# A change to a kernel

A Trainium2 kernel in Tile. Each change is traced through the code before it is run; then its result is given, and at the end why.

## The inputs

From the reference program:

~~~python
kernel_name = 'mk_conv_preact_d4_conv_nhwc192_1dd14b'
~~~

The reference program's inputs, by name, type and shape:

~~~text
x: float32 [8, 56, 56, 192]
L0_conv_p_w: float32 [576, 192]
L0_conv_p_b: float32 [576]
L0_conv_q_w: float32 [576, 192]
L0_conv_q_b: float32 [576]
L0_conv_v_w: float32 [576, 192]
L0_conv_v_b: float32 [576]
L0_conv_o_w: float32 [192, 576]
L0_conv_o_b: float32 [192]
L0_conv_slope: float32 [1, 576]
L0_conv_t1_w0: float32 [32, 1]
L0_conv_t1_b0: float32 [32]
L0_conv_t1_ws: float32 [3, 32, 32]
L0_conv_t1_bs: float32 [3, 32]
L0_conv_t1_wo: float32 [576, 32]
L0_conv_t1_bo: float32 [576]
L0_conv_t2_w0: float32 [32, 1]
L0_conv_t2_b0: float32 [32]
L0_conv_t2_ws: float32 [3, 32, 32]
L0_conv_t2_bs: float32 [3, 32]
L0_conv_t2_wo: float32 [576, 32]
L0_conv_t2_bo: float32 [576]
L1_conv_gamma: float32 [192]
L1_conv_beta: float32 [192]
L1_conv_w_qkv: float32 [192, 576]
L1_conv_b_qkv: float32 [576]
L1_conv_rel_table: float32 [169, 6]
L1_conv_w_proj: float32 [192, 192]
L1_conv_b_proj: float32 [192]
L1_conv_mask_matrix: float32 [64, 49, 49]
L2_conv_W_in: float32 [192, 384]
L2_conv_b_in: float32 [384]
L2_conv_conv_w: float32 [384, 1, 3, 3]
L2_conv_ln_g: float32 [384]
L2_conv_ln_b: float32 [384]
L2_conv_W_out: float32 [384, 192]
L2_conv_b_out: float32 [192]
L3_conv_dw_kernel: float32 [7, 7, 1, 192]
L3_conv_dw_bias: float32 [192]
L3_conv_ln_gamma: float32 [192]
L3_conv_ln_beta: float32 [192]
L3_conv_w0: float32 [192, 768]
L3_conv_b0: float32 [768]
L3_conv_w1: float32 [768, 192]
L3_conv_b1: float32 [192]
L3_conv_gamma: float32 [192]
~~~

## The kernel

This version passes the check below. Parts that the changes do not touch are left out, as marked.

~~~python
from contextlib import ExitStack
import numpy as np
import concourse.bass as bass
import concourse.tile as tile
from concourse import mybir
from concourse.masks import make_identity
from concourse._compat import with_exitstack
F32 = mybir.dt.float32
AF = mybir.ActivationFunctionType
ALU = mybir.AluOpType
AX = mybir.AxisListType
PSUM = bass.MemoryType.PSUM
# ... lines 13 to 19 stand in the diff
DCH = [(0, 128), (128, 128), (256, 128), (384, 128), (512, 64)]
NSUB = D1 // 64
PASSES = [((0, 1), (0, 1, 2, 3)), ((2, 3), (4, 5, 6, 7)), ((4,), (8,))]
# ... lines 23 to 28 stand in the diff
_CHANNELS = {
    "x": -1, "L0_conv_p_w": 1, "L0_conv_q_w": 1, "L0_conv_v_w": 1, "L0_conv_o_w": 0, "L0_conv_o_b": 0,
    "L1_conv_gamma": 0, "L1_conv_beta": 0, "L1_conv_w_qkv": 0, "L1_conv_w_proj": 1, "L1_conv_b_proj": 0,
    "L2_conv_W_in": 0, "L2_conv_W_out": 1, "L2_conv_b_out": 0,
    "L3_conv_dw_kernel": -1, "L3_conv_dw_bias": 0, "L3_conv_ln_gamma": 0, "L3_conv_ln_beta": 0,
# ... lines 34 to 36 left out
C2 = 384
EXP = 768
NPAIR = H // 2
NB = NPAIR + 3
WS = 64
QR = 56 * 64
OP = 2 * WS
BAND = 4 * OP
BL = BAND + OP
CG = 16
# ... lines 47 to 50 left out
NH = NT // 2
NTH = NH // TT
PH = NPAIR // 2
QT = [(h0, k, min(4, (28 - h0) // 2)) for h0 in range(0, 28, 8) for k in range(min(4, (28 - h0) // 2))]
QROW = {28 * s + h0 + nk * r + k: 28 * s + h0 + 2 * k + r for s in range(2) for h0, k, nk in QT for r in range(2)}
# ... lines 56 to 62 stand in the diff
VOFF = {}
NV = 0
for _n, _k in _VECS:
    VOFF[_n] = NV
    NV += _k
# ... lines 68 to 72 left out
def kernel_body(ctx: ExitStack, tc: tile.TileContext, a: dict, out: bass.AP):
    nc = tc.nc
    nimg = a["x"].shape[0]
    const = ctx.enter_context(tc.tile_pool(name="const", bufs=1))
    dram = ctx.enter_context(tc.tile_pool(name="dram", bufs=1, space=DRAM))
    def load_halves(pool, src, name):
        t = pool.tile([128, 3, NH], F32, name=name)
        for s in range(2):
            nc.sync.dma_start(
                t[64 * s:64 * s + 64], src.rearrange("(j p) n -> p j n", p=64)[:, :, s * NH:(s + 1) * NH]
            )
        return t
    def resident(name, eng=nc.sync, pool=const):
# ... lines 86 to 88 left out
    vecs = resident("vecs")
    gmath = resident("gmath")
    def vec(name, i=0, rows=128):
        o = VOFF[name] + i
        return vecs[0:rows, o:o + 1]
    ident = const.tile([128, 128], F32, name="ident")
    make_identity(nc, ident)
    eps5 = const.tile([128, 1], F32, name="eps5")
    nc.gpsimd.memset(eps5, 1e-5)
    eps6 = const.tile([128, 1], F32, name="eps6")
    nc.gpsimd.memset(eps6, 1e-6)
    lsb = const.tile([128, 3], F32, name="lsb")
# ... lines 101 to 126 left out
                ps = psum.tile([128, 512], F32, name=name, tag="mm", bufs=3)
# ... lines 128 to 146 left out
        for _ in steps:
# ... lines 148 to 151 left out
    def ln_var(st, nch, pool):
        P, _, n, _ = st.shape
        new = lambda name: pool.tile([P, 2, PH], F32, name=name)[:, :, 0:n]
# ... lines 155 to 162 left out
    def ln_rows(mean, var, eps, pool):
        P, _, n = var.shape
        new = lambda name: pool.tile([P, 2, PH], F32, name=name)[:, :, 0:n]
        rs, mr = new("ln_rs"), new("ln_mr")
        nc.scalar.activation(rs, var, AF.Sqrt, bias=eps[0:P])
# ... lines 168 to 172 left out
    def toeplitz_rows(psum, pool, rows):
# ... lines 174 to 200 left out
            nc.vector.tensor_scalar(h, pos, vec(m + "w0", 0, 32), vec(m + "b0", 0, 32), ALU.mult, ALU.add)
# ... lines 202 to 234 left out
        parts = [z[toep_row(0):].rearrange("(s k) n -> k s n", k=64) for z in (left, right)]
        def row(i, w0):
# ... lines 237 to 269 left out
        def add(g):
            bm = pool.tile([128, 3, 2, 2, 2, WN], F32, name="bmt", bufs=1)
            for h in range(HEADS):
                nc.vector.tensor_tensor(
                    bm[:, h % 3, h // 3], mks[g].rearrange("p (z y) m -> p y z m", z=2),
                    bt[:, h:h + 1].unsqueeze(1).to_broadcast([128, 2, 2, WN]), ALU.add,
                )
            nc.gpsimd.dma_start(bmask[g], bm.rearrange("p a b y z m -> p (a b y z m)"))
# ... lines 278 to 294 left out
        of = [psum.tile([128, 2, 512], F32, name=n, tag="qv")[:, 0, 0:1] for n in ("gh_m", )]
# ... lines 296 to 303 left out
        of.append(psum.tile([128, 2, 512], F32, name="gh_v", tag="qv")[:, 0, 0:1])
        nc.tensor.matmul(of[1], gmath, d, start=True, stop=True)
        nc.scalar.activation(sc, of[1], AF.Sqrt, bias=eps5)
# ... lines 307 to 379 left out
    def layer0_gate(g, o, x, xn, pool, psum, w_p, w_o, fresh):
        def project(t, u):
            c = 2 * g + u
            ps = psum.tile([128, 2, 512], F32, name="pj", bufs=1)
            for j in range(3):
                for s in range(2):
                    nc.tensor.matmul(
                        ps[:, s, 0:TT], w_p[64 * s:64 * s + 64, j, 128 * c:128 * c + 128],
                        xn[64 * s:64 * s + 64, j, bass.ts(t, TT)], start=(j == 0), stop=(j == 2),
                    )
            return ps
        def silu(u, ps, pp):
            nc.scalar.activation(pp[:, u], ps[:, :, 0:TT], AF.Silu, bias=vec("p_b", 2 * g + u))
        def turn(t, s, pp):
# ... lines 394 to 398 left out
            xs = pp[:, :, s].rearrange("p u (i w) -> p u i w", i=7)
            ot = ot.rearrange("p i (u w) -> p u i w", u=2)[:, :, 0:7, 0:W]
            nc.vector.tensor_tensor(xs, xs, ot, ALU.mult)
        def out(t, j, pp):
# ... lines 403 to 409 left out
            xs = x[:, j, bass.ts(t, TT)]
# ... lines 411 to 414 left out
        new = lambda: pool.tile([128, 2, 2, TT], F32, name="pp", bufs=1)
# ... lines 416 to 436 left out
    def layer0_gate_last(o, x, xn, pool, psum, w_p, w_o):
        c = 4
        d0, M = DCH[c]
        for t in range(0, NTH, 2):
# ... lines 441 to 459 left out
            for j in range(3):
                if j == 0:
                    ys = [psum.tile([128, TT], F32, name="y") for _ in range(2)]
                else:
                    both = psum.tile([128, 2, 512], F32, name="yl", tag=("pj", "ot")[j - 1], bufs=1)
# ... lines 465 to 471 left out
                if j == 0:
                    for u in range(2):
                        xs = x[:, j, bass.ts(t + u, TT)]
                        nc.vector.tensor_tensor(xs, xs, ys[u], ALU.add)
                else:
                    xs = x[:, j, t * TT:(t + 2) * TT].rearrange("p (u n) -> p u n", u=2)
# ... lines 478 to 481 left out
    def layer0_mix(pool, raws, psum, ops, w_p, w_o, loaded):
# ... lines 483 to 533 left out
        for _ in range(2):
# ... lines 535 to 539 left out
        for b in range(nimg):
            for p, (chunks, subs) in enumerate(PASSES):
# ... lines 542 to 552 left out
                if p == 2 and b + 1 < nimg:
                    x.append(load(b + 1))
                for i, at in enumerate(range(0, 64 // nu * len(subs), 8)):
                    layer0_products(ops[n % 2], nu, lcs[n], rcs[n])
                    part = 64 * (nu - 1) + W
                    if p < 2:
                        nc.scalar.copy(os[p][0:part, at:at + 8], ops[n % 2][0:part])
                    else:
                        nc.scalar.copy(
# ... lines 562 to 572 left out
                    elif p or i in (4, 5, 6, 7, 8, 9, 11, 12, 14):
# ... lines 574 to 583 left out
    def layer1_weights(pool, psum):
        w_qkv = resident("w_qkv", nc.gpsimd, pool)
        w_proj = resident("w_proj", nc.gpsimd, pool)
        ones2 = pool.tile([128, 128], F32, name="ones2", bufs=1)
        nc.gpsimd.memset(ones2, 0.0)
# ... lines 589 to 620 stand in the diff
            ps = psum.tile([128, 2, 512], F32, name="wmean", tag="qv")[:, 0, 0:C]
            for j in range(3):
                nc.tensor.matmul(ps, ones2, w_qkv[:, j, cs], start=(j == 0), stop=(j == 2))
            nc.vector.tensor_tensor(
                w_qkv[:, :, cs], w_qkv[:, :, cs], ps.unsqueeze(1).to_broadcast([128, 3, C]), ALU.subtract
            )
        nc.gpsimd.dma_start(wgd, w_qkv)
    def rolled(dram_image, tile_image, g, store, queues=(nc.sync,)):
        d = dram_image.rearrange("(j p) (h w) -> p j h w", p=64, w=W)
        g0 = 7 * g
        for s, rows in ((0, ((g0, g0 + 7),)), (1, ((21, 25), (25, 28)) if g == 3 else ((g0, g0 + 7),))):
            for h0, h1 in rows:
# ... lines 633 to 638 left out
    def in_slots(xr, at):
        v = xr[:, at:at + GW]
        dims = [list(d) for d in v.ap]
        return bass.AP(v.tensor, v.offset, [dims[0], [PW, 4], [64, 2], [1, WN]])
    def in_pairs(z):
        return z.rearrange("p (k z t) -> p k z t", z=2, t=WN)
    def layer1_norm(b, x, pool, psum, consts, first=False):
        ones32, sel = consts[4:]
        xr = pool.tile([128, XR], F32, name="xr")
        blocks = xr[:, 0:12 * GW].rearrange("p (g j n) -> p g j n", j=3, g=4)
        pads = xr[:, 0:12 * GW].rearrange("p (a n) -> p a n", n=PW)
        nc.gpsimd.memset(pads[:, :, WN:64], 0.0)
        nc.gpsimd.memset(xr[:, 12 * GW:], 0.0)
        rs = pool.tile([128, TT], F32, name="rs1", bufs=1)
        msq = pool.tile([128, TT], F32, name="msq", bufs=1)
        yield xr
        sc, sh = scsh1[:, 0, b:b + 1], scsh1[:, 1, b:b + 1]
        def windows(g):
            xg = x[:, :, 7 * g:7 * g + 7]
            copies = []
            for j in range(3):
                for z, nw in ((0, 4), (1, 3)):
                    dst = blocks[:, g, j].rearrange("p (k n) -> p k n", n=PW)[:, 0:nw, 64 * z:64 * z + WN]
                    src = xg[:, j, :, 3 + 28 * z:3 + 28 * z + 7 * nw].rearrange("p i (w j) -> p w i j", j=7)
# ... lines 663 to 673 left out
        def squares(g, sq):
            for z in range(2):
                src = blocks[:, g].rearrange("p c (k n) -> p c k n", n=PW)[:, :, :, 64 * z:64 * z + WN]
# ... lines 677 to 687 left out
        def scaled(g):
            bp = psum.tile([128, 512], F32, name="rstd", tag="mm", bufs=3)[:, 0:TT]
            nc.tensor.matmul(bp, sel[32 * g:32 * g + 32], rs[32 * g:32 * g + 32], start=True, stop=True)
            for z in range(2):
                xs = blocks[:, g].rearrange("p c (k n) -> p c k n", n=PW)[:, :, :, 64 * z:64 * z + WN]
                by = bp[:, 4 * WN * z:4 * WN * (z + 1)].rearrange("p (k t) -> p k t", t=WN)
                by = by.unsqueeze(1).to_broadcast([128, 3, 4, WN])
                nc.vector.tensor_tensor(xs, xs, by, ALU.mult)
        for g0, n in ((0, 1), (1, 1), (2, 2)) if first else ((0, 2), (2, 2)):
            sqs = []
            for g in range(g0, g0 + n):
                yield from windows(g)
                sqs.append(pool.tile([128, 2, 3, 4 * WN], F32, name="sq", bufs=2))
                yield from squares(g, sqs[-1])
            ps = psum.tile([128, 512], F32, name="stat", tag="mm", bufs=3)
            for j in range(3):
                for k in range(n):
                    nc.tensor.matmul(
                        in_pairs(ps[32 * k:32 * k + 32, 0:TT]), ones32, in_slots(xr, (3 * (g0 + k) + j) * GW),
# ... lines 707 to 712 left out
            rows = slice(64, 64 + 32 * n)
            for z in range(2):
                src = in_pairs(ps[0:32 * n, 0:TT])[:, :, z]
                nc.scalar.activation(
                    msq[rows, 4 * WN * z:4 * WN * (z + 1)].rearrange("p (k t) -> p k t", t=WN), src, AF.Square
                )
            to = slice(32 * g0, 32 * (g0 + n))
            nc.vector.tensor_tensor(rs[to], ps[rows, 0:TT], msq[rows], ALU.subtract)
            yield
            if first:
                yield from finish(to)
# ... lines 724 to 726 left out
        if first:
            return
        yield from finish(slice(0, 128))
        for g in range(4):
            scaled(g)
# ... lines 732 to 772 stand in the diff
            for y, hh, r, p, z in np.ndindex(2, 2, 3, 2, 2):
                at = WN * (2 * (2 * y + p) + z)
                nc.tensor.matmul(
                    S[64 * p:64 * p + WN, 8 * r + 4 * hh + 2 * y + z, 0:WN],
                    qk[s][32 * r:32 * r + 32, 0, hh, at:at + WN], qk[s][32 * r:32 * r + 32, 1, hh, at:at + WN],
                    start=True, stop=True,
                )
            ev = es[g % 2][s][:, :, 0:WN]
            nc.vector.tensor_tensor(ev, S[:, :, 0:WN], bm, ALU.add)
            mx = pool.tile([128, 24], F32, name="mx")
            nc.vector.tensor_reduce(mx, ev, AX.X, ALU.max)
            nc.gpsimd.tensor_tensor(ev, ev, mx.unsqueeze(2).to_broadcast([128, 24, WN]), ALU.subtract)
        def exponents(s):
            ev = es[g % 2][s][:, :, 0:WN]
            nc.scalar.activation(ev, ev, AF.Exp)
        def shares(s):
            ev = es[g % 2][s][:, :, 0:WN]
            sm = pool.tile([128, 24], F32, name="sm")
            nc.vector.tensor_reduce(sm, ev, AX.X, ALU.add)
            nc.vector.reciprocal(sm, sm)
# ... lines 793 to 805 stand in the diff
            for k in range(4):
                at = 8 * i + 2 * k
                nc.tensor.transpose(
                    tp[:, 128 * k:128 * k + 128], e[:, at:at + 2].rearrange("p a b -> p (a b)"), ident
                )
            dst = et[:, 4 * i:4 * i + 4].rearrange("p a b -> p (a b)")
            if i % 2 == 0:
                nc.scalar.copy(dst, tp)
            else:
# ... lines 815 to 854 stand in the diff
        nc.gpsimd.memset(x[0:64, :, 0], 0.0)
        nc.gpsimd.memset(x[64:128, :, R2 - 3:R2], 0.0)
        src = x2[b].rearrange("(j p) (h w) -> p j h w", p=64, w=W)
        queue.dma_start(x[0:64, :, 1:R2], src[:, :, 0:R2 - 1])
        queue.dma_start(x[64:128, :, 0:R2 - 3], src[:, :, R2 - 1:H])
        return x
    def layer2_scale(b, x, pool):
# ... lines 862 to 864 left out
        tc.keep_in_program_order(nc.vector.tensor_scalar(xn[:, :, :, 0:W], x, sc, sh, ALU.mult, ALU.add))
# ... lines 866 to 868 left out
    def layer2_in(b, xn, pool, psum, w_in, b_in, halfway):
        pt = pool.tile([128, C2, P2], F32, name="pt")
        nh = R2 // 2
        for i in range(nh):
            ns = 2 if i + nh < P2 else 1
            ps = psum.tile([128, 2, 512], F32, name="pin")
            for j in range(3):
                for s in range(ns):
                    nc.tensor.matmul(
                        ps[:, s, 0:C2], xn[64 * s:64 * s + 64, j, 2 * i:2 * i + 2].rearrange("p h w -> p (h w)"),
# ... lines 879 to 882 left out
            dst = bass.AP(pt.tensor, pt.offset + i, [dims[0], [nh, ns], [P2, C2]])
            nc.vector.tensor_tensor(dst, ps[:, 0:ns, 0:C2], b_in[:, v, 0:ns], ALU.add)
# ... lines 885 to 889 left out
        nc.sync.dma_start(pd[b][:, n:C2], pt[:, n:C2])
    def layer2_mix(first):
        band = a["band2"]
        with ExitStack() as st:
# ... lines 894 to 896 left out
            NG = nimg * NPAIR
# ... lines 898 to 901 left out
            def load(g):
                cs = slice(g * CG2, (g + 1) * CG2)
                wt = pool.tile([128, CG2, 256], F32, name="wt2")
                src = bass.AP(band.tensor, band.offset + g * CG2 * BL2, [[1, 128], [BL2, CG2], [1, 256]])
# ... lines 906 to 913 left out
            def front(c4, wt, zc):
                ps = psum.tile([128, 2, 512], F32, name="cv2")
                for i in range(4):
                    dst = ps[:, i // 2, NG * (i % 2):NG * (i % 2 + 1)].rearrange("p (b n) -> p b n", n=NPAIR)
# ... lines 918 to 922 left out
                loc, rows, sums = (
# ... lines 924 to 939 left out
            def back(c4, yc, loc, sums):
# ... lines 941 to 948 left out
                for i in range(2):
                    src = ps[:, i, 0:2 * NG].rearrange("p (c b n) -> p b c n", c=2, n=NPAIR)
                    dst = yc[:, :, c4 + 2 * i:c4 + 2 * i + 2]
# ... lines 952 to 984 left out
    def layer2_turned(k, s, yt, y, psum):
        nn = min(4, PH - 4 * k)
        for m in range(3):
# ... lines 988 to 990 left out
            nc.scalar.activation(
                y[:, m, s, 0:2 * W * nn], tp[:, 0:nn].rearrange("p i n -> p (i n)"), AF.Identity,
                bias=vec("be2", m), scale=vec("g2", m),
            )
    def layer2_out(k, j, y, x, psum, w_out):
        n0 = 4 * k
        nt = 2 * W * min(4, PH - n0)
        ps = psum.tile([128, 512], F32, name="po2")
# ... lines 999 to 1004 left out
        xs = x[:, j, 2 * W * n0:2 * W * n0 + nt]
        nc.vector.scalar_tensor_tensor(xs, ps[:, 0:nt], vec("b_out", j), xs, ALU.add, ALU.add)
    def layer3_in(b, x, zp, pool, psum):
# ... lines 1008 to 1026 left out
        for j in range(3):
# ... lines 1028 to 1030 left out
            for m0 in range(0, PH + 1, 4):
# ... lines 1032 to 1040 left out
                dst = zt[:, :, 1 + m0:1 + m0 + n2]
                dst = bass.AP(dst.tensor, dst.offset, [list(dst.ap[0]), [1, n2], [PH, 2], [NB, 64]])
# ... lines 1043 to 1047 left out
    def convolve(first, dwb):
        band = a["band"]
        with ExitStack() as st:
            pool = st.enter_context(tc.tile_pool(reuse_waits="tile", name="cv", bufs=2))
            psum = st.enter_context(tc.tile_pool(reuse_waits="tile", name="cvp", bufs=3, space=PSUM))
            for g in range(C // CG):
                cs = slice(g * CG, g * CG + CG)
                wt = pool.tile([OP, CG, BAND], F32, name="wt")
                src = bass.AP(band.tensor, band.offset + g * CG * BL, [[1, OP], [BL, CG], [1, BAND]])
# ... lines 1057 to 1064 left out
                for c4 in range(0, CG, 4):
                    ps = psum.tile([OP, 2, 512], F32, name="cps")
                    for i in range(4):
                        dst = ps[:, i // 2, 256 * (i % 2):256 * (i % 2) + nimg * NPAIR]
# ... lines 1069 to 1074 left out
                    for j in range(2):
                        src = ps[:, j].rearrange("p (i z) -> p i z", i=2)[:, :, 0:nimg * NPAIR]
                        src = src.rearrange("p i (b n) -> p b i n", n=NPAIR)
                        dst = yc[:, :, c4 + 2 * j:c4 + 2 * j + 2]
# ... lines 1079 to 1096 left out
    def layer3_norm(yl, pool, psum, dwb):
# ... lines 1098 to 1101 left out
        if not first:
# ... lines 1103 to 1107 left out
            rows = ln_var(in_halves(st), C, pool)
# ... lines 1109 to 1121 left out
        for i0 in range(0, PH + 4, 4):
# ... lines 1123 to 1129 left out
            if ready is not None:
                i1 = i0 - 4
                ni = min(4, PH - i1)
                for j in range(3):
# ... lines 1134 to 1138 left out
                    src = tp[:, 0:ni].rearrange("p i (s w) -> p i s w", s=2)
                    dims = [list(z) for z in src.ap]
                    src = bass.AP(
                        src.tensor, src.offset + OP - 1,
                        [dims[0], dims[1], [-dims[2][0], 2], [-dims[3][0], W]],
                    )
                    dst = y[:, j, 2 * W * i1:2 * W * (i1 + ni)].rearrange("p (i s w) -> p i s w", s=2, w=W)
                    nc.scalar.activation(dst, src, AF.Identity, bias=vec("be3", j), scale=vec("g3", j))
            ready = following
    def layer3_out(b, y, x, pool, psum, between):
        for t in range(NTH):
            ts = bass.ts(t, TT)
            hid = pool.tile([128, 6, 2, TT], F32, name="hid")
            for m in range(6):
                ps = psum.tile([128, 2, 512], F32, name="ph")
                for j in range(3):
                    for s in range(2):
                        nc.tensor.matmul(
                            ps[:, s, 0:TT], w0[64 * s:64 * s + 64, j, m * 128:(m + 1) * 128],
                            y[64 * s:64 * s + 64, j, ts], start=(j == 0), stop=(j == 2),
                        )
                nc.scalar.activation(hid[:, m], ps[:, :, 0:TT], AF.Gelu, bias=vec("b0", m))
                if m % 2:
                    between()
            for j in range(3):
                ps = psum.tile([128, TT], F32, name="po3")
                for m in range(6):
                    for s in range(2):
                        nc.tensor.matmul(
                            ps[64 * s:64 * s + 64], w1[:, m, 64 * j:64 * j + 64], hid[:, m, s],
# ... lines 1169 to 1171 left out
                nc.scalar.activation(z, ps, AF.Identity, bias=lsb[:, j:j + 1], scale=vec("ls", j))
                xs = x[:, j, ts]
                nc.vector.tensor_tensor(xs, xs, z, ALU.add)
            for s in range(2):
                o0 = s * NH + t * TT
                nc.sync.dma_start(
                    out[b].rearrange("(j p) n -> p j n", p=64)[:, :, o0:o0 + TT], x[64 * s:64 * s + 64, :, ts]
# ... lines 1179 to 1185 stand in the diff
        pool = st.enter_context(tc.tile_pool(reuse_waits="tile", name="qv", bufs=2))
        psum = st.enter_context(tc.tile_pool(reuse_waits="tile", name="qvp", bufs=4, space=PSUM))
        w_qv = resident("w_qv", nc.scalar, pool)
        b_qv = pool.tile([2 * W, 2, D1], F32, name="b_qv", bufs=1)
        nc.scalar.dma_start(b_qv.rearrange("p a d -> p (a d)"), a["b_qv"].partition_broadcast(2 * W))
        tz = st.enter_context(tc.tile_pool(reuse_waits="tile", name="tz", bufs=2))
        x = layer0_load(0, pool)
        rows, masks = [], []
        coefs, bias = toeplitz_rows(psum, tz, rows), build_bias_mask(psum, tz, masks)
# ... lines 1195 to 1199 left out
        next(bias)
        run(layer0_in(0, x, pool, psum))
        def pop(todo, n=1):
            for _ in range(min(n, len(todo))):
                todo.pop(0)()
        for b in range(nimg):
            between = {i: [lambda i=i: pop(rows, 1 if i % 4 else 0)] for i in range(2 * PH)}
            if b == 0:
                for i in range(2 * PH):
                    between[i].append(lambda: next(coefs, None))
            elif b == 1:
                between[13].append(lambda: next(bias, None))
                between[25].append(lambda: pop(masks))
            elif b == 2:
                for i in range(6):
                    between[4 * i + 1].append(lambda: next(centred, None))
            if b:
                between[19].append(lambda: pop(masks))
            ahead = iter(())
            if b + 1 < nimg:
                following = layer0_load(b + 1, pool)
                ahead = layer0_in(b + 1, following, pool, psum)
                for i in range(7, 2 * PH):
                    between[i].append(lambda: next(ahead, None))
# ... lines 1224 to 1228 left out
    with ExitStack() as st:
        pool = st.enter_context(tc.tile_pool(reuse_waits="tile", name="mix", bufs=2))
        psum = st.enter_context(tc.tile_pool(reuse_waits="tile", name="mixp", bufs=2, space=PSUM))
# ... lines 1232 to 1237 left out
        def loaded():
            raws.close()
            xpool = images.enter_context(tc.tile_pool(reuse_waits="tile", name="l1x", bufs=3, side="right"))
            x.append(xpool)
            for _ in range(-nimg % 3):
                xpool.tile([128, 3, H // 2, W], F32, name="x1")
            x.append(layer1_image(xpool))
# ... lines 1245 to 1250 left out
    with ExitStack() as st:
        pool = st.enter_context(tc.tile_pool(reuse_waits="tile", name="l1", bufs=2))
        psum = st.enter_context(tc.tile_pool(reuse_waits="tile", name="l1p", bufs=1, space=PSUM))
        wg = pool.tile([128, 3, 3 * C], F32, name="wg", bufs=1)
        nc.scalar.dma_start(wg, wgd)
        w_proj = resident("w_proj", nc.scalar, pool)
        ones32 = pool.tile([128, 32], F32, name="ones32", bufs=1)
        sel = pool.tile([128, 128], F32, name="sel", bufs=1)
        nc.scalar.dma_start(sel, a["sel"])
        nc.vector.memset(ones32, 0.0)
        for s in range(2):
            nc.vector.memset(ones32[64 * s:64 * s + 64, 16 * s:16 * s + 16], 1.0 / C)
        consts = (wg, bq, w_proj, bpr, ones32, sel)
        xpool = x.pop(0)
        own = layer1_norm(0, x[0], pool, psum, consts, True)
        xr = [next(own)]
        S = psum.tile([128, 24, 64], F32, name="S")
        es = [[pool.tile([128, 24, 64], F32, name=f"e{k}{s}", bufs=1) for s in range(2)] for k in range(2)]
        for _ in range(11):
            next(own)
        nc.vector.memset(S, 0.0)
        for e in es[0] + es[1]:
            nc.gpsimd.memset(e, 0.0)
        if nimg > 1:
            x.append(layer1_image(xpool))
# ... lines 1276 to 1287 stand in the diff
        last = slice(nimg - 1, nimg)
        gn, stats = [], []
        for b in range(nimg):
            gn.append(pool.tile([128, 3, NTH, 6], F32, name="gh_st"))
            steps = iter(())
            if b + 1 < nimg:
                steps = layer1_norm(b + 1, x[b + 1], pool, psum, consts)
                xr.append(next(steps))
            for g in range(4):
                if g == 1 and b + 2 < nimg:
                    x.append(layer1_image(xpool))
# ... lines 1299 to 1301 left out
                if g == 1 and b == 0:
                    run(gn_finish(mv1[:, last], scsh1[:, 0, last], scsh1[:, 1, last], pool, psum, "mm"))
                if g == 1 and b:
                    gn_aggregate(gn[b - 1], mv2[:, b - 1])
                if g == 1 and b == nimg - 1:
                    run(gn_finish(mv2[:, 0:b], scsh2[:, 0, 0:b], scsh2[:, 1, 0:b], pool, psum, "mm"))
                if g == 3:
                    run(steps)
                parts, now = layer1_mix(g, x[b], values, pool, psum, es, consts, gn[b])
                parts.update(softmax, G=stats)
                if g < 3 or b + 1 < nimg:
                    values, of_next, softmax = layer1_scores((g + 1) % 4, xr[b + (g == 3)], pool, psum, S, es, consts)
                    parts.update(of_next)
                for kind in plan:
                    if kind == "N":
                        next(steps, None)
                    elif parts.get(kind):
                        parts[kind].pop(0)()
# ... lines 1320 to 1328 left out
        psum = st.enter_context(tc.tile_pool(reuse_waits="tile", name="l2ip", bufs=4, space=PSUM))
# ... lines 1330 to 1342 left out
    with ExitStack() as st:
# ... lines 1344 to 1347 left out
        psum = st.enter_context(tc.tile_pool(reuse_waits="tile", name="l2op", bufs=2, space=PSUM))
# ... lines 1349 to 1356 left out
        rows, own, steps, ready, y = [None], stat(), iter(()), None, None
# ... lines 1358 to 1398 left out
    with ExitStack() as st:
        lpool = st.enter_context(tc.tile_pool(reuse_waits="tile", name="l3y", bufs=2, side="right"))
        dwb = lpool.tile([OP, C], F32, name="dwb", bufs=1)
        nc.gpsimd.dma_start(dwb, a["dw_b"].partition_broadcast(OP))
        yl = [lpool.tile([OP, C, NPAIR], F32, name="yl")]
        convolve(yl[0], dwb)
        pool = st.enter_context(tc.tile_pool(reuse_waits="tile", name="l3o", bufs=2))
        psum = st.enter_context(tc.tile_pool(reuse_waits="tile", name="l3op", bufs=2, space=PSUM))
        w0 = resident("w0", nc.gpsimd, pool)
        w1 = resident("w1", nc.gpsimd, pool)
        x = [layer3_image(0, pool)]
        if nimg > 1:
            yl.append(layer3_load(1, lpool))
# ... lines 1412 to 1418 left out
        for b in range(nimg):
            if b + 2 < nimg:
                yl.append(layer3_load(b + 2, lpool))
            if b + 1 < nimg:
                steps = layer3_norm(yl[b + 1], pool, psum, dwb)
                y.append(next(steps))
                x.append(layer3_image(b + 1, pool))
            layer3_out(b, y[b], x[b], pool, psum, between)
            run(steps)
def _lay_out(inp):
    f = {k: np.asarray(v) for k, v in inp.items()}
    for k, axis in _CHANNELS.items():
        f[k] = f[k].take(CPERM, axis)
    def cols(v, p, n):
        o = np.zeros((128, n), np.float32)
        v = np.concatenate([v, np.zeros(p * n - v.size, np.float32)])
        o[:p] = v.reshape(n, p).T
        return o
    def both(v):
# ... lines 1438 to 1450 stand in the diff
    }
    for i in (1, 2):
        v[f"m{i}_w0"] = cols(l0(f"t{i}_w0").reshape(-1), 32, 1)
        v[f"m{i}_b0"] = cols(l0(f"t{i}_b0"), 32, 1)
        v[f"m{i}_bs"] = cols(l0(f"t{i}_bs").reshape(-1), 32, 3)
    band = np.zeros((C, BL), np.float32)
    for i in range(7):
        band[:, 124 + WS * i:131 + WS * i] = l3("dw_kernel")[i, :, 0].T
    band2 = np.zeros((C2, BL2), np.float32)
    for i in range(3):
        band2[:, 126 + 64 * i:129 + 64 * i] = l2("conv_w")[:, 0, i]
    at = 127 - (64 * np.arange(2)[:, None] + np.arange(W))
    eye, near = np.eye(W), 0.6 ** np.abs(np.arange(W)[:, None] - np.arange(W))
    ema = np.zeros((128, 2, 2, W))
    for r in range(2):
        for s in range(2):
            ema[at[r], 0, s] = (1.1 * eye + 0.1 * near) if r == s else -eye / 6.0
            ema[at[r], 1, s] = 0.1 * 0.6 ** (1 - s if r else s) * eye
    b_in = np.zeros((2, 64, 3, 2, C2), np.float32)
    b_in[:, 0:W] = l2("b_in")
# ... lines 1471 to 1477 stand in the diff
    sel[:, 0, 0, 0] = sel[:, 1, 0, 1] = 1.0
    sel = sel.reshape(128, 128)
    twice = lambda w: np.tile(w.reshape((3, 64) + w.shape[1:]).swapaxes(0, 1), (2,) + (1,) * w.ndim)
    group = np.arange(128) % 64 // 2
    rows = [h0 + nk * r + k for h0, k, nk in QT for r in range(2)]
    gmath = np.where(group[:, None] == group, 0.25, 0.0).astype(np.float32)
    return {k: np.ascontiguousarray(z) for k, z in {
        "band": band, "dw_b": l3("dw_bias"),
        "x": f["x"].reshape(-1, 2, NH, 3, 64).transpose(0, 1, 4, 3, 2).reshape(-1, 128, 3, NH),
        "xq": f["x"].reshape(-1, 2, H // 2, W, 3, 64)[:, :, rows].transpose(0, 1, 5, 4, 2, 3).reshape(-1, 128, 3, NH),
        "vecs": np.concatenate([v[n] for n, _ in _VECS], axis=1),
        "pos": np.broadcast_to(np.where(lag >= 0, lag, -56 - lag), (32, 111)).astype(np.float32),
        "rev49": np.eye(WN, dtype=np.float32)[::-1],
        "gmath": gmath,
        "w_p": twice(l0("p_w").T), "w_qv": twice(np.stack([l0("q_w").T[:, DPERM], l0("v_w").T[:, DPERM]], axis=1)),
        "b_qv": np.concatenate([l0("q_b")[DPERM], l0("v_b")[DPERM]]),
# ... lines 1494 to 1500 stand in the diff
        "w0": twice(l3("w0")), "w1": blocks(l3("w1")),
    }.items()}
def kernel(**inputs):
    import concourse.bacc as _bacc
# ... lines 1505 to 1508 left out
    for name, v in laid.items():
        arrays[f"in_{name}_dram"] = v
        args[name] = nc.dram_tensor(f"in_{name}_dram", v.shape, F32, kind="ExternalInput").ap()
    out = nc.dram_tensor("out_0_dram", (B, C, NT), F32, kind="ExternalOutput").ap()
# ... lines 1513 to 1515 left out
    got = np.asarray(r.results[0]["out_0_dram"])
    return np.ascontiguousarray(got.transpose(0, 2, 1)[:, :, np.argsort(CPERM)]).reshape(B, H, W, C)
~~~

## The check

Each version is built for the chip and then run in the instruction-level simulator with its race detector on. The run must end, and the outputs must be finite and agree with the reference within bounds. A version can fail by a data race, a semaphore race, a deadlock, NaN or inf, wrong values, a read of memory that it has not written, or a refusal by the build. The simulator fills memory that was never written with NaN and refuses most reads of bytes that still belong to an earlier tile. Tile gives a tile its slot at its first write; tiles of one tag take their slots in the order in which the code first writes them, while other ready work may be reordered; a deadlock over slots is found when the kernel is built. The race detector takes semaphore waits and drains, with what follows from them, as order. Queue order serves between TensorE's matmuls and transposes, except in the row-tile case below; on another engine it does not order a compute instruction's write after an earlier compute instruction's read, whatever the distance. It also counts as data races, when nothing orders them, two engines on one PSUM bank and 32-partition quadrant, reads included; two matmuls from different row tiles of one tiling mode into one bank and quadrant; and two Pool instructions in which different Q7 cores both read or both write the same 16 partitions, the cores being counted from each operand's start partition. A wait on an engine's compute instruction covers its earlier compute instructions. Most reads of SBUF or PSUM bytes last written under another tensor's name are refused, padding included.

## Change 1, to the kernel above

~~~diff
--- before.py
+++ after.py
@@ -13,7 +13,6 @@
 DRAM = bass.MemoryType.DRAM
 B, H, W, C = 8, 56, 56, 192
 NT = H * W
-HC = 96
 TT = 392
 NTT = NT // TT
 D1 = 576
@@ -23,6 +22,7 @@
 DPERM = [128 * c + 32 * (s % 4) + i for cs, ss in PASSES[:2] for s in ss for c in cs for i in range(32)]
 DPERM += range(512, D1)
 HEADS, HD, WN = 6, 32, 49
+MOVES = (((0, 96, 0, 0), (96, 128, 64, 1)), ((96, 128, 64, 1), (0, 96, 0, 0)), ((0, 64, 0, 1), (64, 128, 0, 1)))
 PW, GW = 64 + WN, 4 * (64 + WN)
 XR = 12 * GW + 64 - WN
 CPERM = [6 * (q // 2) + 2 * j + q % 2 for j in range(3) for q in range(64)]
@@ -56,7 +56,7 @@
 _VECS = [
     ("p_b", 5), ("slope", 5), ("bo1", 5), ("bo2", 5), ("o_b", 3),
     ("m1_w0", 1), ("m1_b0", 1), ("m1_bs", 3), ("m2_w0", 1), ("m2_b0", 1), ("m2_bs", 3),
-    ("g1", 3), ("be1", 3), ("bq", 2), ("bv", 2), ("bpr", 3),
+    ("g1", 3), ("be1", 3), ("bq", 3), ("bv", 2), ("bpr", 3),
     ("g2", 3), ("be2", 3), ("b_out", 3),
     ("g3", 3), ("be3", 3), ("b0", 6), ("b1", 3), ("ls", 3),
 ]
@@ -589,32 +589,33 @@
         for s in range(2):
             nc.gpsimd.memset(ones2[64 * s:64 * s + 64, 64 * s:64 * s + 64], 1.0 / C)
         yield
-        bv = pool.tile([HC, 2], F32, name="bv", bufs=1)
-        for which, t in ((0, bq), (2, bv)):
+        bv = pool.tile([128, 2], F32, name="bv", bufs=1)
+        for name, t, parts in (("bq", bq, ((0, 128), (128, 128), (256, 128))), ("bv", bv, ((384, 128), (512, 64)))):
             ps = psum.tile([128, 2, 512], F32, name="bias", tag="qv")[:, 0]
-            for m in range(2):
-                c0 = which * C + HC * m
+            o = VOFF[name]
+            for m, (c0, n) in enumerate(parts):
                 for j in range(3):
                     nc.tensor.matmul(
-                        ps[0:HC, m:m + 1], w_qkv[0:64, j, c0:c0 + HC], vec("be1", j, 64), start=(j == 0), stop=(j == 2)
-                    )
-            o = VOFF["bq" if which == 0 else "bv"]
-            nc.vector.tensor_tensor(t, ps[0:HC, 0:2], vecs[0:HC, o:o + 2], ALU.add)
+                        ps[0:n, m:m + 1], w_qkv[0:64, j, c0:c0 + n], vec("be1", j, 64), start=(j == 0), stop=(j == 2)
+                    )
+                nc.vector.tensor_tensor(t[0:n, m:m + 1], ps[0:n, m:m + 1], vecs[0:n, o + m:o + m + 1], ALU.add)
         nc.vector.tensor_scalar(bq, bq, HD ** -0.5, None, ALU.mult)
         yield
         ps = psum.tile([128, 2, 512], F32, name="bias", tag="qv")[:, 0]
         for s in range(2):
             for j in range(3):
-                for m in range(2):
+                for m, n in enumerate((128, 64)):
                     nc.tensor.matmul(
-                        ps[64 * s:64 * s + 64, j:j + 1], w_proj[:, m, 64 * j:64 * j + 64], bv[:, m:m + 1],
+                        ps[64 * s:64 * s + 64, j:j + 1], w_proj[0:n, m, 64 * j:64 * j + 64], bv[0:n, m:m + 1],
                         start=(m == 0), stop=(m == 1),
                     )
         o = VOFF["bpr"]
         nc.vector.tensor_tensor(bpr, ps[:, 0:3], vecs[:, o:o + 3], ALU.add)
         for j in range(3):
             nc.vector.tensor_scalar(w_qkv[:, j], w_qkv[:, j], vec("g1", j), None, ALU.mult)
-        nc.vector.tensor_scalar(w_qkv[:, :, 0:C], w_qkv[:, :, 0:C], HD ** -0.5, None, ALU.mult)
+        for c0, n in ((0, 96), (224, 96)):
+            cs = slice(c0, c0 + n)
+            nc.vector.tensor_scalar(w_qkv[:, :, cs], w_qkv[:, :, cs], HD ** -0.5, None, ALU.mult)
         for which in range(3):
             yield
             cs = slice(which * C, (which + 1) * C)
@@ -732,41 +733,34 @@
             yield
     def layer1_scores(g, xr, pool, psum, S, es, consts):
         wg, bq = consts[0:2]
-        qk = [pool.tile([HC, 2, 2, TT], F32, name=f"qk{s}", bufs=1) for s in range(2)]
+        qk = [pool.tile([96, 2, 2, TT], F32, name=f"qk{s}", bufs=1) for s in range(2)]
         v = [pool.tile([128, 4, C], F32, name=f"v{s}") for s in range(2)]
-        def project(which, m):
-            ps = [psum.tile([128, 512], F32, name="qk_ps", tag="mm", bufs=3)[0:HC, 0:TT] for s in range(2)]
-            c0 = which * C + m * HC
+        def project(m):
+            ps = [psum.tile([128, 512], F32, name="qk_ps", tag="mm", bufs=3)[:, 0:TT] for s in range(2)]
             for j in range(3):
                 for s in range(2):
                     nc.tensor.matmul(
-                        in_pairs(ps[s]), wg[64 * s:64 * s + 64, j, c0:c0 + HC],
+                        in_pairs(ps[s]), wg[64 * s:64 * s + 64, j, 128 * m:128 * m + 128],
                         in_slots(xr[64 * s:64 * s + 64], (3 * g + j) * GW), start=(j == 0), stop=(j == 2),
                     )
             for s in range(2):
-                if which == 0:
-                    nc.scalar.activation(qk[s][:, 0, m], ps[s], AF.Identity, bias=bq[:, m:m + 1])
-                elif s == 0:
-                    nc.scalar.copy(qk[s][:, 1, m], ps[s])
-                else:
-                    nc.vector.tensor_copy(qk[s][:, 1, m], ps[s])
-        def values(k0):
-            ps = [psum.tile([128, 512], F32, name="v_ps", tag="mm", bufs=3)[:, 0:2 * C] for s in range(2)]
-            for k in range(2):
-                for j in range(3):
-                    for s in range(2):
-                        t0 = (3 * g + j) * GW + PW * (k0 + k)
-                        nc.tensor.matmul(
-                            ps[s][:, C * k:C * k + C], xr[64 * s:64 * s + 64, t0:t0 + 128],
-                            wg[64 * s:64 * s + 64, j, 2 * C:3 * C], start=(j == 0), stop=(j == 2),
-                        )
-            for s in range(2):
-                dst = v[s][:, k0:k0 + 2].rearrange("p w c -> p (w c)")
-                if s == 0:
-                    nc.scalar.copy(dst, ps[s])
-                else:
-                    nc.vector.tensor_copy(dst, ps[s])
-        mxs = [None, None]
+                for i, (p0, p1, to, slot) in enumerate(MOVES[m]):
+                    dst, src = qk[s][to:to + p1 - p0, i, slot], ps[s][p0:p1]
+                    if i == 0:
+                        nc.scalar.activation(dst, src, AF.Identity, bias=bq[p0:p1, m:m + 1])
+                    else:
+                        nc.vector.tensor_copy(dst, src)
+        def values(k):
+            ps = [psum.tile([128, 512], F32, name="v_ps", tag="mm", bufs=3)[:, 0:C] for s in range(2)]
+            for j in range(3):
+                for s in range(2):
+                    t0 = (3 * g + j) * GW + PW * k
+                    nc.tensor.matmul(
+                        ps[s], xr[64 * s:64 * s + 64, t0:t0 + 128], wg[64 * s:64 * s + 64, j, 2 * C:3 * C],
+                        start=(j == 0), stop=(j == 2),
+                    )
+            nc.scalar.copy(v[0][:, k], ps[0])
+            nc.vector.tensor_copy(v[1][:, k], ps[1])
         def scores(s):
             bm = pool.tile([128, 24, WN], F32, name="bm")
             nc.sync.dma_start(bm.rearrange("p a b -> p (a b)"), bmask[4 * s + g])
@@ -793,13 +787,12 @@
             nc.gpsimd.tensor_tensor(ev, ev, sm.unsqueeze(2).to_broadcast([128, 24, WN]), ALU.mult)
         each = lambda f: [lambda s=s: f(s) for s in range(2)]
         return v, dict(
-            Q=[lambda which=which, m=m: project(which, m) for which in range(2) for m in range(2)],
-            V=[lambda k0=k0: values(k0) for k0 in (0, 2)], E=each(scores),
+            Q=[lambda m=m: project(m) for m in range(3)], V=[lambda k=k: values(k) for k in range(4)], E=each(scores),
         ), dict(X=each(exponents), Y=each(shares))
     def layer1_mix(g, x, v, pool, psum, es, consts, st):
         w_proj, bpr = consts[2:4]
         ets = [pool.tile([128, 12, 128], F32, name="et") for _ in range(2)]
-        oa = [pool.tile([HC, 2, TT], F32, name=f"oa{s}", bufs=1) for s in range(2)]
+        oa = [pool.tile([128, 3, 4 * WN], F32, name=f"oa{s}", bufs=1) for s in range(2)]
         def turn(s, i):
             e, et = es[g % 2][s], ets[s]
             tp = psum.tile([128, 512], F32, name="et_ps", tag="et", bufs=2)
@@ -815,40 +808,71 @@
                 nc.vector.tensor_copy(dst, tp)
         def mix(s):
             et = ets[s]
-            po = [psum.tile([128, 512], F32, name="po", tag="et", bufs=2)[0:HC, 0:TT] for _ in range(2)]
-            for y, p, hh, r, z in np.ndindex(2, 2, 2, 3, 2):
+            po = [psum.tile([128, 512], F32, name="po", tag="et", bufs=2) for _ in range(2)]
+            for y, p, h, z in np.ndindex(2, 2, HEADS, 2):
                 k = 2 * y + p
+                row, col = (HD * h, 0) if h < 4 else (64 * z + HD * (h - 4), 4 * WN)
                 nc.tensor.matmul(
-                    po[z][32 * r:32 * r + 32, 4 * WN * hh + WN * k:4 * WN * hh + WN * k + WN],
-                    v[s][64 * z:64 * z + WN, k, HC * hh + HD * r:HC * hh + HD * r + HD],
-                    et[64 * z:64 * z + WN, 4 * r + 2 * hh + y, 64 * p:64 * p + WN],
+                    po[z][row:row + HD, col + WN * k:col + WN * k + WN],
+                    v[s][64 * z:64 * z + WN, k, HD * h:HD * h + HD],
+                    et[64 * z:64 * z + WN, 4 * (h % 3) + 2 * (h // 3) + y, 64 * p:64 * p + WN],
                     start=True, stop=True,
                 )
             for z in range(2):
-                dst = oa[s][:, :, 4 * WN * z:4 * WN * (z + 1)]
-                src = po[z].rearrange("p (m n) -> p m n", m=2)
-                if z == 0:
-                    nc.scalar.copy(dst, src)
-                else:
-                    nc.vector.tensor_copy(dst, src)
-        def project(j):
-            ps = psum.tile([128, 512], F32, name="pr", tag="mm", bufs=3)[:, 0:TT]
-            for m in range(2):
+                copy, rows = (nc.scalar.copy, nc.vector.tensor_copy)[z], slice(64 * z, 64 * z + 64)
+                copy(oa[s][:, z], po[z][:, 0:4 * WN])
+                copy(oa[s][rows, 2], po[z][rows, 4 * WN:8 * WN])
+        def update(j, rows, w, c):
+            xs = x[:, j, 7 * g:7 * g + 7, c:c + w]
+            nc.vector.scalar_tensor_tensor(xs, rows, bpr[:, j:j + 1], xs, ALU.add, ALU.add)
+        by_row = lambda v: v.rearrange("p (w i j) -> p i w j", i=7, j=7)
+        wide = lambda ps: ps[:, 0:TT].rearrange("p (i w j) -> p i w j", i=7, j=7)
+        half = lambda ps: ps[:, 0:4 * WN].rearrange("p (i w j) -> p i w j", i=7, j=7)
+        new = lambda: psum.tile([128, 512], F32, name="pr", tag="mm", bufs=3)
+        pr = []
+        def rest(j, z, out):
+            for s in range(2):
+                rows = slice(64 * z, 64 * z + 64)
+                nc.tensor.matmul(
+                    out[64 * s:64 * s + 64], w_proj[rows, 1, 64 * j:64 * j + 64], by_row(oa[s][rows, 2]),
+                    start=False, stop=True,
+                )
+        def add(j):
+            rows = pr[j][:, 0:TT].rearrange("p (i w) -> p i w", w=W)
+            update(j, rows[:, :, 0:53], 53, 3)
+            update(j, rows[:, :, 53:56], 3, 0)
+        def project_two():
+            for j in range(2):
+                pr.append(new())
                 for s in range(2):
                     nc.tensor.matmul(
-                        ps[64 * s:64 * s + 64].rearrange("p (i w j) -> p i w j", i=7, j=7),
-                        w_proj[:, m, 64 * j:64 * j + 64],
-                        oa[s][:, m].rearrange("p (w i j) -> p i w j", i=7, j=7), start=(m == 0), stop=(m == 1),
-                    )
-            rows = ps.rearrange("p (i w) -> p i w", w=W)
-            for w0, w1, c0 in ((0, 53, 3), (53, 56, 0)):
-                xs = x[:, j, 7 * g:7 * g + 7, c0:c0 + w1 - w0]
-                nc.vector.scalar_tensor_tensor(xs, rows[:, :, w0:w1], bpr[:, j:j + 1], xs, ALU.add, ALU.add)
+                        wide(pr[j])[64 * s:64 * s + 64], w_proj[:, 0, 64 * j:64 * j + 64],
+                        by_row(oa[s][:, 0:2].rearrange("p z n -> p (z n)")), start=True, stop=False,
+                    )
+            for zs in ((0, 1), (1, 0)):
+                for j, z in enumerate(zs):
+                    rest(j, z, wide(pr[j])[:, :, 4 * z:4 * z + 4])
+            add(0)
+        def project_one():
+            add(1)
+            ps = [new() for _ in range(2)]
+            for z in range(2):
+                for s in range(2):
+                    nc.tensor.matmul(
+                        half(ps[z])[64 * s:64 * s + 64], w_proj[:, 0, 128:192], by_row(oa[s][:, z]),
+                        start=True, stop=False,
+                    )
+            for z in range(2):
+                rest(2, z, half(ps[z]))
+            rows = [p[:, 0:4 * WN].rearrange("p (i w) -> p i w", w=28) for p in ps]
+            update(2, rows[0], 28, 3)
+            update(2, rows[1][:, :, 0:25], 25, 31)
+            update(2, rows[1][:, :, 25:28], 3, 0)
         def statistics(j):
             nc.vector.bn_stats(st[:, j, g], x[:, j, 7 * g:7 * g + 7].rearrange("p h w -> p (h w)"))
         return dict(
             T=[lambda s=s, i=i: turn(s, i) for s in range(2) for i in range(3)],
-            P=[lambda s=s: mix(s) for s in range(2)], R=[lambda j=j: project(j) for j in range(3)],
+            P=[lambda s=s: mix(s) for s in range(2)], R=[project_two, project_one],
         ), [lambda j=j: statistics(j) for j in range(3)]
     def layer2_image(b, xpool, queue):
         x = xpool.tile([128, 3, R2, W], F32, name="x2")
@@ -1179,7 +1203,7 @@
                 )
     scsh, scsh1, scsh2 = (const.tile([128, 2, nimg], F32, name=n) for n in ("scsh", "scsh1", "scsh2"))
     mv1, mv2 = (const.tile([128, nimg, 2], F32, name=n) for n in ("mv1", "mv2"))
-    bq, bpr = (const.tile([p, n], F32, name=z) for p, n, z in ((HC, 2, "bq"), (128, 3, "bpr")))
+    bq, bpr = (const.tile([p, n], F32, name=z) for p, n, z in ((128, 3, "bq"), (128, 3, "bpr")))
     raws = ExitStack()
     blocks = raws.enter_context(tc.tile_pool(reuse_waits="tile", name="raws", bufs=2, side="right"))
     with ExitStack() as st:
@@ -1276,12 +1300,12 @@
             for g in range(4):
                 rolled(x1[1], x[1], g, False)
         values, ahead, softmax = layer1_scores(0, xr[0], pool, psum, S, es, consts)
-        for kind in "QVQVQQEE":
+        for kind in "QVVQVVQEE":
             ahead[kind].pop(0)()
             for _ in range(4):
                 next(own, None)
         run(own)
-        plan = "X Q Y V X G Q Y N T T T N Q N P N G V N N T T T N G N N P N Q N R N E N R G E N R".split()
+        plan = "X Q Y V X G V Q Y N T T T N V N P N G N N T T T N Q N P N G V N E N R N G E N R N".split()
         st.enter_context(tc.manual_schedule(
             engines={mybir.EngineType.PE, mybir.EngineType.Activation, mybir.EngineType.DVE, mybir.EngineType.Pool}
         ))
@@ -1438,13 +1462,14 @@
         return np.tile(v.reshape(3, 64).T, (2, 1))
     l0 = lambda n: f["L0_conv_" + n]
     l1 = lambda n: f["L1_conv_" + n]
+    heads = np.r_[0:96, 352:384, 192:288, 160:192, 96:160, 288:352, 384:576]
     l2 = lambda n: f["L2_conv_" + n]
     l3 = lambda n: f["L3_conv_" + n]
     v = {
         "p_b": cols(np.concatenate([l0("p_b"), l0("p_b")[512:]]), 128, 5), "slope": cols(l0("slope").reshape(-1)[DPERM], 128, 5),
         "bo1": cols(l0("t1_bo")[DPERM], 128, 5), "bo2": cols(l0("t2_bo")[DPERM], 128, 5), "o_b": both(l0("o_b")),
         "g1": both(l1("gamma")), "be1": both(l1("beta")),
-        "bq": cols(l1("b_qkv")[0:C], HC, 2), "bv": cols(l1("b_qkv")[2 * C:], HC, 2), "bpr": both(l1("b_proj")),
+        "bq": cols(l1("b_qkv")[heads][0:C2], 128, 3), "bv": cols(l1("b_qkv")[2 * C:], 128, 2), "bpr": both(l1("b_proj")),
         "g2": cols(l2("ln_g"), 128, 3), "be2": cols(l2("ln_b"), 128, 3), "b_out": both(l2("b_out")),
         "g3": both(l3("ln_gamma")), "be3": both(l3("ln_beta")),
         "b0": cols(l3("b0"), 128, 6), "b1": both(l3("b1")), "ls": both(l3("gamma")),
@@ -1471,7 +1496,8 @@
     b_in[0, :, 0, 0] = 0.0
     b_in[1, :, 2, 1] = 0.0
     lag = np.arange(111) - 55
-    halves = lambda w: w.reshape(2, HC, -1).transpose(1, 0, 2)
+    w_proj = l1("w_proj")
+    w_proj = np.stack([w_proj[0:128], np.tile(w_proj[128:C], (2, 1))], axis=1)
     blocks = lambda w: w.reshape(-1, 128, w.shape[-1]).transpose(1, 0, 2)
     w_o = np.concatenate([l0("o_w").T, l0("o_w").T[512:]])
     sel = np.zeros((4, 2, 16, 2, 64), np.float32)
@@ -1494,7 +1520,7 @@
         "w_o": blocks(w_o),
         "wsT": np.stack([l0("t1_ws"), l0("t2_ws")]).transpose(3, 0, 1, 2),
         "woT": np.stack([l0("t1_wo").T[:, DPERM], l0("t2_wo").T[:, DPERM]], axis=1),
-        "w_qkv": twice(l1("w_qkv")), "w_proj": halves(l1("w_proj")), "sel": sel,
+        "w_qkv": twice(l1("w_qkv")[:, heads]), "w_proj": w_proj, "sel": sel,
         "rel": l1("rel_table")[::-1].T, "mask": l1("mask_matrix"),
         "w_in": twice(l2("W_in")), "b_in": b_in.reshape(128, 3, 2, C2), "band2": band2,
         "ema": ema.reshape(128, 2, 2 * W).astype(np.float32), "w_out": blocks(l2("W_out")),
~~~

### Trace

**1. The hunks, in order.**
- `HC` removed; `MOVES` added; `bq` in `vecs` widens from 2 to 3 columns.
- `layer1_weights`: `bv` becomes [128, 2]; bias matmuls run in chunks of 128/64 (tag `qv`); `bpr` contracts K=128 then K=64; the q scale covers columns 0:96 and 224:320.
- `layer1_scores`: `project(m)` fills 128 partitions of two `mm` banks, evacuated by `MOVES`; `values(k)` handles one window pair.
- `layer1_mix`: `oa` becomes [128, 3, 196]; `po` (tag `et`) uses 128 partitions; `project_two` and `project_one` (tag `mm`, 3 slots) replace `project(j)`.
- `bq` becomes [128, 3]; new prologue string and plan.
- Host: `heads` permutation of `w_qkv` and `b_qkv`; `w_proj` as [128, 2, 192], with rows 128:192 repeated on both partition halves.

**2. Does `heads` agree with `MOVES`?** q occupies source columns 0:192, k 192:384, 32 per head. `scores` reads head 3·hh + r at `qk[s][32r:32r+32, i, hh]`.
- m=0: columns 0:96 (q heads 0–2) go to i=0, slot 0, rows 0:96. Columns 352:384 (k head 5) go to i=1, slot 1, rows 64:96.
- m=1: the first move takes rows 96:128, source 160:192 (q head 5), to i=0, slot 1, rows 64:96. The second takes rows 0:96, source 192:288 (k heads 0–2), to i=1, slot 0.
- m=2: rows 0:64, source 96:160 (q heads 3, 4), go to i=0, slot 1. Rows 64:128, source 288:352 (k heads 3, 4), go to i=1, slot 1, rows 0:64.

All four (i, slot) blocks receive rows 0:96. The q columns in the new order are 0:96, 224:256 and 256:320, exactly `((0, 96), (224, 96))`. The bias `bq[p0:p1, m]` sits on the rows of its source. The k bias is dropped as before; it shifts each softmax row by a constant.

**3. ScalarE and VectorE on one `qk_ps` bank?** For m=0 ScalarE reads quadrants 0–2 and VectorE quadrant 3; m=1 is the reverse; m=2 splits 0–1 against 2–3. No quadrant is shared. The K=64 matmuls of half s write only `ps[s]`, so each row tile has its own bank, in `values(k)` too.

**4. Bias path.** `parts` for `bv` are (384, 128) and (512, 64), ending at 576. `bv[64:128, 1]` is never written, and the read is `bv[0:n, m]` with n=64 for m=1, so it is never read. Each column's group ends with j=2 before the next `start=True`, which clears bits and not data. For `bpr`, m=0 is K=128 and m=1 is K=64 on rows 0:64: two tiling modes, and only row tile 0 in the second. The body of `resident` is left out.

**5. `mix`.** v column `HD * h` equals the old 96·hh + 32·r, and the `et` index matches with r = h % 3, hh = h // 3. Heads 0–3 write rows 32h, columns 49k (0:196). Heads 4 and 5 write rows 64z + 0/32, columns 196:392. Row tile 64z writes only `po[z]`. The copies read `po[z][:, 0:196]` and `po[z][rows, 196:392]`, both fully written over k = 0..3, and one engine reads each bank. `oa[s][:, 2]` gets rows 0:64 from z=0 and 64:128 from z=1. Output partition 96 is new in `mix`; the Trainium skill, "TensorE: Matmul & The Clock Gate", lists 0/32/64/96 as tile positions.

**6. `project_two`, in issue order.** Output partitions are 64s:64s+64.
- a: `pr[0]`, K=128, s=0,1, `start=True`.
- b: `pr[1]`, the same.
- c: `rest(0, 0)`: operand rows 0:64, into `pr[0]`, windows 0:4.
- d: `rest(1, 1)`: operand rows 64:128, into `pr[1]`, windows 4:8.
- e: `rest(0, 1)`: operand rows 64:128, into `pr[0]`, windows 4:8.
- f: `rest(1, 0)`: operand rows 0:64, into `pr[1]`, windows 0:4.

The values: the s=1 `start` clears bits only on quadrants 2–3, and a and b set them on columns 0:392. On the chip `stop=True` leaves them set, so by these bits c to f accumulate there, each window once.

The question: do two row tiles of one tiling mode write one bank and quadrant? c and e are both K=64, M=64. c is row tile 0 and e is row tile 64, both into `pr[0]`: quadrants 0–1 for s=0, 2–3 for s=1. Their columns are disjoint, but the rule goes by bank and quadrant. The Trainium skill, "PSUM — Partial Sum Buffer", states that different row tiles must not access one bank at once and that software has to synchronise them.

What orders e after c? Only d's two matmuls stand between them, and the check does not accept queue order across row tiles. e reads `oa[s][64:128, 2]`, written by VectorE in `mix` before c was issued, so that wait is not on c. No other engine reads `pr[0]` until `add(0)`, after f. Tile gives two TensorE instructions on one tile queue order only. Nothing printed puts a semaphore or drain between c and e, and d with f repeats the pattern on `pr[1]`. This is a race by the check's rule, first met at b=0, g=0, at the first `R`.

**7. `project_one`.** Row tile z writes only `ps[z]`, a bank each, so the fault of step 6 is absent here. Columns: z=0 covers w 0:28 to x columns 3:31; z=1 covers 28:53 to 31:56 and 53:56 to 0:3. That matches the roll in `add`.

**8. Slots of `mm`.** `project_two` takes two slots and `add(0)` frees one. `pr[1]` stays live across "N G E N", leaving two slots for `stat` or `rstd`. `add(1)` is issued before the two `new()` tiles are first written, so it does not depend on them. At most three are live, even if an `N` step holds one tile over a yield; those yields are partly left out. No cycle shows.

**9. Plan counts.** Q 3, V 4, E 2, R 2, T 6, P 2, X 2, Y 2, matching the lists. G appears four times; with three entries the last meets an empty list, and `parts.get(kind)` skips it. Both E follow the third Q. "QVVQVVQEE" has 3, 4 and 2. Each R follows both P.

**10. Space.** `oa` shrinks from 3136 to 2352 bytes per partition; `bq` and `vecs` grow by 4 bytes each. PSUM tags and slot counts are unchanged.

**11. Forecast.** Layout, scaling, written bytes and slots close in steps 2 to 5 and 7 to 10. The one fault found is in step 6: row tiles 0 and 64 of the same mode write `pr[0]`, and likewise `pr[1]`, with queue order alone between them. It does not depend on the schedule. The race detector is expected to report a PSUM bank conflict at the first `project_two`.

Verdict before the run: it fails with a data race (chance of passing: 22 in 100).

### Result

The version failed with a data race.

~~~text
PsumBankConflict: PSUM bank conflict (core 0): PE WRITE(pr_17811) and the earlier PE WRITE(pr_17811) both use PSUM bank 4, partitions 0-31, and nothing orders them: the earlier instruction is PE instruction #10798 and engine PE is only synchronized with PE instructions through #10744. PSUM collision: two Tensor Engine matmuls from different row tiles (stationary operands at SBUF partitions 0 and 64, tiling mode 64x64) write the same PSUM bank quadrant (partitions 0-63 and 0-63) without ordering. The PE array runs different row tiles of one tiling mode concurrently; on trn2 this is NRT error 1004 (PSUM_COLLISION) at 4 or more fp32 columns per matmul and silently wrong sums at 1-2 columns.
Prior Instruction I-17817 :  PE Matmult out=[dt.float32@pr_17811_set:[[512, 64], [56, 7], [1, 28]]] in=[dt.float32@oa0_17500_set+392:[[588, 64], [7, 7], [49, 4], [1, 7]], dt.float32@w_proj_sb_17164_set+192:[[384, 64], [1, 64]]] start_tensor_calc=False stop_tensor_calc=True tile_size=(64, 64) tile_position=(0, 0) 
Current Instruction I-17821 :  PE Matmult out=[dt.float32@pr_17811_set+28:[[512, 64], [56, 7], [1, 28]]] in=[dt.float32@oa0_17500_set+38024:[[588, 64], [7, 7], [49, 4], [1, 7]], dt.float32@w_proj_sb_17164_set+24768:[[384, 64], [1, 64]]] start_tensor_calc=False stop_tensor_calc=True tile_size=(64, 64) tile_position=(64, 0) 
~~~

## Trying a fix

Step 6 found this fault. I-17817 is its matmul c at s=0 (oa0, row tile 0) and I-17821 its e (row tile 64), both in `pr_17811`, bank 4. The repair gives each `z` its own bank, as `project_one` does, for every `j`, keeping both row tiles in use.

~~~diff
--- before.py
+++ after.py
@@ -827,8 +827,6 @@
             nc.vector.scalar_tensor_tensor(xs, rows, bpr[:, j:j + 1], xs, ALU.add, ALU.add)
         by_row = lambda v: v.rearrange("p (w i j) -> p i w j", i=7, j=7)
-        wide = lambda ps: ps[:, 0:TT].rearrange("p (i w j) -> p i w j", i=7, j=7)
         half = lambda ps: ps[:, 0:4 * WN].rearrange("p (i w j) -> p i w j", i=7, j=7)
         new = lambda: psum.tile([128, 512], F32, name="pr", tag="mm", bufs=3)
-        pr = []
         def rest(j, z, out):
             for s in range(2):
@@ -838,40 +836,23 @@
                     start=False, stop=True,
                 )
-        def add(j):
-            rows = pr[j][:, 0:TT].rearrange("p (i w) -> p i w", w=W)
-            update(j, rows[:, :, 0:53], 53, 3)
-            update(j, rows[:, :, 53:56], 3, 0)
-        def project_two():
-            for j in range(2):
-                pr.append(new())
-                for s in range(2):
-                    nc.tensor.matmul(
-                        wide(pr[j])[64 * s:64 * s + 64], w_proj[:, 0, 64 * j:64 * j + 64],
-                        by_row(oa[s][:, 0:2].rearrange("p z n -> p (z n)")), start=True, stop=False,
-                    )
-            for zs in ((0, 1), (1, 0)):
-                for j, z in enumerate(zs):
-                    rest(j, z, wide(pr[j])[:, :, 4 * z:4 * z + 4])
-            add(0)
-        def project_one():
-            add(1)
+        def project(j):
             ps = [new() for _ in range(2)]
             for z in range(2):
                 for s in range(2):
                     nc.tensor.matmul(
-                        half(ps[z])[64 * s:64 * s + 64], w_proj[:, 0, 128:192], by_row(oa[s][:, z]),
+                        half(ps[z])[64 * s:64 * s + 64], w_proj[:, 0, 64 * j:64 * j + 64], by_row(oa[s][:, z]),
                         start=True, stop=False,
                     )
             for z in range(2):
-                rest(2, z, half(ps[z]))
+                rest(j, z, half(ps[z]))
             rows = [p[:, 0:4 * WN].rearrange("p (i w) -> p i w", w=28) for p in ps]
-            update(2, rows[0], 28, 3)
-            update(2, rows[1][:, :, 0:25], 25, 31)
-            update(2, rows[1][:, :, 25:28], 3, 0)
+            update(j, rows[0], 28, 3)
+            update(j, rows[1][:, :, 0:25], 25, 31)
+            update(j, rows[1][:, :, 25:28], 3, 0)
         def statistics(j):
             nc.vector.bn_stats(st[:, j, g], x[:, j, 7 * g:7 * g + 7].rearrange("p h w -> p (h w)"))
         return dict(
             T=[lambda s=s, i=i: turn(s, i) for s in range(2) for i in range(3)],
-            P=[lambda s=s: mix(s) for s in range(2)], R=[project_two, project_one],
+            P=[lambda s=s: mix(s) for s in range(2)], R=[lambda: [project(0), project(1)], lambda: project(2)],
         ), [lambda j=j: statistics(j) for j in range(3)]
     def layer2_image(b, xpool, queue):
~~~

In `project(j)`, K=64 row tile 64z writes only `ps[z]`, so two row tiles no longer meet in one bank. The list keeps two `R` entries, as the plan has. The first takes four `mm` tiles over three slots; the updates of j=0 come before the tiles of j=1 are written, so no cycle arises. Columns 28, 25 and 3 sum to 56. The risk is a fault the first message hid, in left-out norm or store lines. Chance of passing: 86 in 100.

The patched version passed the check.

The run confirms that a bank per `z` removes the conflict and that four `mm` tiles in the first `R` fit three slots; the patched version was not run on a chip. The patch cures the fault and adds no wait between the two row tiles of one `j`. It gives up the 392-column matmuls for j=0 and 1: eight matmuls per `j` in place of six, and three updates in place of two. No other printed place needs the mend.

## Why change 1 failed

Two matmuls from different row tiles of one tiling mode must not write one PSUM bank and quadrant unordered, whatever columns they take. The check states this, and the Trainium skill, "PSUM — Partial Sum Buffer", agrees, leaving the synchronisation to software. Before the change, `project(j)` contracted 96 rows from partition 0 in every matmul, so only one row tile was in use. Whether the matmuls in between would keep the pair apart on a chip was not run.

The trace in hindsight. Step 6 decided it. Its second pair, d and f on `pr[1]`, was not reported and is absent from the patched version. Its placing at b=0, g=0 is likely; the message names no trip. Step 8 rested on left-out yields in `layer1_norm`, step 4 on the left-out body of `resident`. The failing version was built and ran up to the race, so its build found no slot deadlock, which bears out step 8. The patched version keeps `heads`, `MOVES`, the bias path, `mix` and the plan, and its pass supports steps 2 to 5 and 9 in the simulator. In step 6, e is meant to accumulate into other columns of a bank and quadrant after c's `stop=True` there. That was not checked against the reference: in the patched version the `stop=True` stands on the last matmul into each bank and quadrant of a tile.

To carry over. When a change splits a contraction into matmuls whose operands start at different SBUF partitions in one tiling mode, list the PSUM bank and quadrant that each row tile writes. Disjoint columns or matmuls in between do not order two row tiles on one bank and quadrant. Put them in separate live PSUM tiles or in different quadrants, or set a wait between them.
